# A change to a kernel

A Trainium2 kernel in raw Bass. Each change is traced through the code before it is run; then its result is given, and at the end why.

## The inputs

From the reference program:

~~~python
kernel_name = 'mk_flamingo_gated_d2_seqx_r8_ba0e2f'
~~~

The reference program's inputs, by name, type and shape:

~~~text
x: float32 [8, 56, 128]
ctx_1024: float32 [8, 1500, 128]
g_xattn: float32 [2]
g_ffn: float32 [2]
L0_ffn_w_q: float32 [128, 1024]
L0_ffn_keys: float32 [8, 32, 2, 64]
L0_ffn_w_down: float32 [8192, 128]
L0_ffn_w_up: float32 [8192, 128]
L1_xattn_Wq: float32 [128, 128]
L1_xattn_bq: float32 [128]
L1_xattn_Wk: float32 [128, 128]
L1_xattn_bk: float32 [128]
L1_xattn_Wv: float32 [128, 128]
L1_xattn_bv: float32 [128]
L1_xattn_Wo: float32 [128, 128]
L1_xattn_bo: float32 [128]
L1_ffn_W_router: float32 [128, 8]
L1_ffn_b_router: float32 [8]
L1_ffn_W1: float32 [8, 128, 512]
L1_ffn_b1: float32 [8, 512]
L1_ffn_W2: float32 [8, 512, 128]
L1_ffn_b2: float32 [8, 128]
~~~

## The kernel

This version passes the check below. Parts that the changes do not touch are left out, as marked.

~~~python
from contextlib import ExitStack
import concourse.bass as bass
from concourse import mybir
ALU = mybir.AluOpType
ACT = mybir.ActivationFunctionType
AX_X = mybir.AxisListType.X
F32 = mybir.dt.float32
BF16 = mybir.dt.bfloat16
I32 = mybir.dt.int32
U32 = mybir.dt.uint32
P = 128
BIG = 1.0e20
EPS = 1.0e-5
def view(ap, dims, offset=0):
    return bass.AP(tensor=ap.tensor, offset=ap.offset + offset, ap=[list(ap.ap[0])] + dims)
def build_gated_layers(nc, x, ctx_in, g_xattn, g_ffn, w_q, keys, w_tab, Wq, bq, Wk, bk, Wv, bv, Wo, bo,
                       W_router, b_router, W1, b1, W2, b2, out, stage=9):
    NB, NJ, D = x.shape
    NI = ctx_in.shape[1]
    TOK = NB * NJ
    LB = P // NB
    C = 100
    NS = NI // C
    assert NS * C == NI and NS < LB and D == P
    BS = LB * (NJ + NS - 2)
    STEPS = NJ + NS - 1
    PADJ = NS - 1
    JW = NJ + PADJ
    SLOT = C + 1
    PIECE = 500
    NPIECE = NI // PIECE
    SPP = PIECE // C
    TB = 5
    NTB = STEPS // TB
    assert NTB * TB == STEPS
    RING = 4
    DT_STEPS = PIECE // C
    JQ = NS * D + 3 * NS * NJ
    NHK, NK = keys.shape[0], keys.shape[1]
    FOLD = w_q.shape[1]
    NH = 16
    DH = D // NH
    HQ = NH * NJ
    NCH = -(-NI // P)
    VT, VTW = NH // 2, 2 * DH + 1
    VW = VT * VTW
    UNITS = NH // 2 * NPIECE
    PRODUCTS = ((0, 0), (0, 1), (0, 2), (1, 0), (1, 1), (2, 0))
    NPR = len(PRODUCTS) * 2 * DH
    KPIECE = 375
    KPB = NI // KPIECE
    NKP = NB * KPB
    EARLY = 12
    assert KPIECE * KPB == NI and 2 * (NKP - EARLY) <= NJ - 1
    BESIDE = [3] * 8 + [2] * (NCH * NB)
    assert 3 * 8 == UNITS and 2 * NCH == UNITS
    MAXROW_AT = 10
    NE, F = W1.shape[0], W1.shape[2]
    FC = F // P
    TT = TOK // 4
    with ExitStack() as ctx:
        def sb(name, shape, dt=F32):
            return ctx.enter_context(nc.sbuf_tensor(name, shape, dt))
        def sem(name):
            return ctx.enter_context(nc.semaphore(name))
        banks = ctx.enter_context(nc.psum_tensor("banks", [P, 8, 512], F32))
        ps = [banks[:, i, :] for i in range(8)]
        ctxT = sb("ctxT", [P, NB * NI])
        N_DIST, N_NAT, N_JUMP, N_R = NB * BS + P, RING * NS * D, NJ * C, (STEPS + 1) * SLOT
        arena = sb("arena", [P, N_DIST + N_NAT + N_JUMP + N_R])
        o_nat, o_jump, o_R = N_DIST, N_DIST + N_NAT, N_DIST + N_NAT + N_JUMP
        dist = arena[0:C, 0:N_DIST]
        nat = arena[0:C, o_nat:o_jump].rearrange("c (r s d) -> c r s d", r=RING, s=NS)
        jump = arena[:, o_jump:o_R]
        R = arena[:, o_R:]
        N_B = TB * C
        work = sb("work", [P, 10 * N_B + TB * SLOT])
        mring = work[:, 0:2 * N_B]
        dts = work[:, 2 * N_B:4 * N_B]
        wk = [[work[:, (4 + 3 * a + i) * N_B:(5 + 3 * a + i) * N_B] for i in range(3)] for a in range(2)]
        gate = work[:, 10 * N_B:]
        taken = 0
        def later(rows, n, dt=F32):
            nonlocal taken
            words = n if dt == F32 else -(-n // 2)
            ap = work[0:rows, taken:taken + words]
            taken += words
            assert taken <= 10 * N_B + TB * SLOT
            return ap if dt == F32 else ap.bitcast(dt)
# ... lines 90 to 101 left out
        key_parts = nc.dram_tensor("key_parts", (NB, 3, P, NI), BF16, kind="Internal").ap()
        query_parts = nc.dram_tensor("query_parts", (3, P, 2 * TOK), BF16, kind="Internal").ap()
        meanw = sb("meanw", [P, P])
        ones = sb("ones", [P, P])
        blk = sb("blk", [P, P])
        first = sb("first", [P, NB])
# ... lines 108 to 110 left out
        lmask = sb("lmask", [P, 4])
        twice = sb("twice", [P, C * 2])
        rowc2 = sb("rowc2", [C, NS])
        acc = sb("acc", [P, NJ])
        e_last = sb("e_last", [P, 1])
        hops = sb("hops", [P, 2, STEPS + 1])
        shf = sb("shf", [P, STEPS + 1])
        zt = mring[:, 0:NB * (NJ + 1)].rearrange("p (b j) -> p b j", b=NB)
        EB = work[0:C, 7 * N_B:7 * N_B + NB * (NJ + 1)].rearrange("c (b j) -> c b j", b=NB)
        Pm = R[0:C, 0:2 * NS * 2 * NJ].rearrange("c (r s n) -> c r s n", r=2, s=NS)
        U = work[:, 8 * N_B:8 * N_B + NB // 2 * D].rearrange("p (t d) -> p t d", d=D)
        o_am = 8 * N_B + NB // 2 * D
        A_RING = 6
        Am = work[0:C, o_am:o_am + A_RING * 2 * NJ].rearrange("c (a n) -> c a n", a=A_RING)
# ... lines 125 to 138 left out
        wqT = R[:, o_fold + 2 * FOLD:o_fold + 3 * FOLD]
        keyT = sb("keyT", [P, FOLD // 2])
        fold = sb("fold", [P, FOLD // 2])
# ... lines 142 to 153 left out
        KPW = NH // 2 * NI // 2
        kp_words = [ctxT[:, 0:KPW], ctxT[:, KPW:2 * KPW], arena[:, 0:KPW]]
        KP = [w.bitcast(BF16).rearrange("p (m i) -> p m i", m=NH // 2) for w in kp_words]
        assert KPW <= N_DIST
        QP = arena[:, o_att + 2 * HQ:o_att + 6 * HQ].bitcast(BF16).rearrange(
            "p (m b n) -> p m b n", m=NH // 2, b=NB)
        Qm = Pt.rearrange("p r n -> p (r n)")[:, 0:2 * TOK]
# ... lines 161 to 165 left out
        QS = later(P, 3 * 2 * TOK, BF16).rearrange("p (x n) -> p x n", x=3)
# ... lines 167 to 173 left out
        OAB = QS.rearrange("p x n -> p (x n)").bitcast(F32)[:, 0:2 * TOK].rearrange("p (a n) -> p a n", a=2)
# ... lines 175 to 199 left out
        s_nat2 = [sem(f"nat_again{b}") for b in range(NB)]
        s_pool = sem("pool_done")
        s_const = sem("constants_done")
        s_dve = sem("dve_done")
        s_act = sem("act_done")
        s_xT = sem("xT_transposed")
        s_xTe = sem("xT_copied")
# ... lines 207 to 227 left out
        s_where = sem("where_to_ready")
        s_jump = sem("jumps_ready")
        s_carry = sem("carries_ready")
        s_desk = sem("last_columns_deskewed")
        s_desk2 = sem("first_columns_deskewed")
        s_hit = sem("hit_ready")
        s_hop = sem("hop_ready")
        s_z = sem("hops_placed")
        s_eb = sem("hops_spread")
        s_ebc = sem("hops_spread_copied")
# ... lines 238 to 249 left out
        s_ks = sem("keys_split")
        s_kd = [sem(f"key_parts_stored{r}") for r in range(4)]
        s_kpl = [sem(f"key_parts_loaded{r}") for r in range(3)]
        s_am = sem("path_starts_ready_by_gpsimd")
        s_amv = sem("path_starts_ready_by_dve")
        s_pm = sem("path_masks_ready")
        s_qs = sem("queries_split")
        s_qd = sem("query_parts_stored")
        s_qp = sem("query_parts_laid")
        s_one = sem("ones_rows_ready")
        s_keyz = sem("key_tiles_zeroed")
        s_keys = sem("keys_loaded")
        s_foldT = sem("fold_inputs_transposed")
        s_foldc = sem("fold_inputs_copied")
        s_fold = sem("keys_folded")
        s_fold_sb = sem("folded_keys_copied")
# ... lines 266 to 310 left out
        s_fc = sem("output_copied")
        R_slot = lambda k, n, lo, cnt: view(R[:, :], [[SLOT, n], [1, cnt]], k * SLOT + lo)
        block = ctx.enter_context(nc.Block())
        @block.sync
        def _(sp):
            sp.dma_start(x_tok[:, :, :], x.rearrange("b j d -> (b j) d").rearrange("(t p) d -> p t d", t=4)
                         ).then_inc(s_x, 16)
# ... lines 318 to 326 left out
            for b in range(RING):
                sp.wait_ge(s_ct, NPIECE * (b + RING + 1))
                sp.wait_ge(s_sq, b + RING + 1)
                sp.dma_start(nat[:, b, :, :], ctx_in[b].rearrange("(s c) d -> c s d", c=C)
                             ).then_inc(s_nat2[b], 16)
            sp.wait_ge(s_dt, NTB * TB // DT_STEPS)
            for b in range(RING, NB):
                o = (b - RING) * NS * D
                sp.dma_start(dist[:, o:o + NS * D].rearrange("c (s d) -> c s d", d=D),
                             ctx_in[b].rearrange("(s c) d -> c s d", c=C)).then_inc(s_nat2[b], 16)
            sp.wait_ge(s_carry, 1)
            for lo, hi, s_d in ((NJ // 2, NJ, s_desk), (0, NJ // 2, s_desk2)):
                for s in range(LB):
                    sp.dma_start(view(jump[s:P - LB + s + 1:LB, :], [[1, (hi - lo) * C]], lo * C).rearrange(
                                     "p (j c) -> p j c", c=C),
                                 view(R[s:P - LB + s + 1:LB, :], [[SLOT, hi - lo], [1, C]], (lo + s) * SLOT + 1)
                                 ).then_inc(s_d, 16)
            sp.wait_ge(s_keyz, 1)
            sp.dma_start(wq_sb[:, :], w_q[:, :]).then_inc(s_keys, 16)
            kv = keys.rearrange("(m a) k p f -> a p k m f", a=2)
# ... lines 347 to 354 left out
            for g in range(VT):
                q, half = 32 * (g % 4), g // 4
                sp.dma_start(WoAB[q:q + r, half, :], Wo[G * g:G * g + r, :]).then_inc(s_w, 16)
                sp.dma_start(bvAB[q:q + r, half:half + 1], bv[G * g:G * g + r].rearrange("(d a) -> d a", a=1)
                             ).then_inc(s_w, 16)
            sp.dma_start(Wr[:, :], W_router[:, :]).then_inc(s_w, 16)
            sp.dma_start(brB[:, :], bass.AP(tensor=b_router.tensor, offset=0, ap=[[0, TT], [1, NE]])
                         ).then_inc(s_w, 16)
            sp.dma_start(b2s[:, :], b2.rearrange("e d -> d e"), allow_slow_non_contiguous=True).then_inc(s_w, 16)
            sp.dma_start(b1s[:, :], b1.rearrange("e (c p) -> p (e c)", p=P), allow_slow_non_contiguous=True
                         ).then_inc(s_w, 16)
            def load_key_parts(b):
                for c, (kx, _) in enumerate(PRODUCTS):
                    sp.dma_start(KP[b % 3][2 * DH * c:2 * DH * (c + 1), :, :],
                                 key_parts[b, kx].rearrange("(m r) i -> r m i", r=2 * DH)
                                 ).then_inc(s_kpl[b % 3], 16)
            for r in range(4):
                sp.wait_ge(s_kd[r], 16 * NKP // 4)
            sp.wait_ge(s_vc, NCH // 4 * NB)
            for b in range(2):
                load_key_parts(b)
            sp.wait_ge(s_qs, 1)
            sp.dma_start(query_parts.rearrange("x p n -> p x n"), QS).then_inc(s_qd, 16)
            sp.wait_ge(s_qd, 16)
            for c, (_, qx) in enumerate(PRODUCTS):
                sp.dma_start(QP[2 * DH * c:2 * DH * (c + 1), :, :, :].rearrange("r m b n -> r m (b n)"),
                             query_parts[qx].rearrange("(m r) n -> r m n", r=2 * DH)).then_inc(s_qp, 16)
            sp.wait_ge(s_otok, 4)
            load_key_parts(2)
# ... lines 384 to 394 left out
        def _(pool):
            n = 0
            def done(ins):
                nonlocal n
                n += 1
                ins.then_inc(s_pool, 1)
# ... lines 401 to 431 left out
            def where_to(k):
                pool.wait_ge(s_sgn, k + 1)
                nc.gpsimd.tensor_tensor(three(wk[k % 2][2][:, :]), view(twice1[:, :], [[0, TB], [1, C]]),
                                        three(wk[k % 2][0][:, :]), ALU.add).then_inc(s_where, 1)
            for k in range(NTB):
                if k >= 1:
                    where_to(k - 1)
                pool.wait_ge(s_scan, TB * (k + 1))
                if k >= 2:
                    pool.wait_ge(s_jump, k - 1)
# ... lines 442 to 444 left out
                nc.gpsimd.tensor_tensor(
                    three(wk[k % 2][1][:, :]), R_slot(t + 1, TB, 0, C),
                    three(mring[:, (k % 2) * TB * C:(k % 2 + 1) * TB * C]), ALU.subtract).then_inc(s_jin, 1)
            where_to(NTB - 1)
            for n in range(NKP + 1):
                if n == EARLY + 4:
                    pool.wait_ge(s_desk, 16 * LB)
                    pool.wait_ge(s_desk2, 16 * LB)
                    nc.gpsimd.memset(keyn, 0.0).then_inc(s_keyz, 1)
                if n < NKP:
                    pool.wait_ge(s_kev, n + 1)
# ... lines 456 to 462 left out
            s_t = s_tabs
            done2 = lambda ins: ins.then_inc(s_t, 1)
            pool.wait_ge(s_lane32, 1)
            done2(nc.gpsimd.tensor_scalar(mk[:, 0:1], l32[:, :], float(DH), None, ALU.is_lt))
            done2(nc.gpsimd.tensor_scalar(mk2[:, :], l32[:, :], float(2 * DH), None, ALU.is_lt))
            pool.wait_ge(s_t, 2)
            done2(nc.gpsimd.tensor_tensor(mk[:, 1:2], mk2[:, :], mk[:, 0:1], ALU.subtract))
            done2(nc.gpsimd.tensor_scalar(mku[:, :], mk2[:, :], -1.0, 1.0, ALU.mult, ALU.add))
            done2(nc.gpsimd.memset(bvAB[:, :], 0.0))
            pool.wait_ge(s_ebc, 1)
            for i in range(NB // 2 * NS):
                g, s = i // NS, i % NS
                if i % 2 == 0:
                    continue
                if i >= A_RING:
                    pool.wait_ge(s_pm, i - A_RING + 1)
                nc.gpsimd.tensor_scalar(
                    Am[:, i % A_RING, :].rearrange("c (b j) -> c b j", j=NJ), EB[:, 2 * g:2 * g + 2, 0:NJ],
                    rowc2[:, s:s + 1], None, ALU.is_le).then_inc(s_am, 1)
            pool.wait_ge(s_uT, 1)
            for r in range(4):
                pool.wait_ge(s_kd[r], 16 * NKP // 4)
            nc.gpsimd.iota(kiota, [[0, 2 * NHK], [1, NK]], base=-NK, channel_multiplier=0,
                           allow_small_or_imprecise_dtypes=True)
# ... lines 487 to 524 left out
        def _(act):
# ... lines 526 to 536 left out
            def dist_of(b):
                act.wait_ge(s_d2, b + 1)
                nc.scalar.activation(view(dist[:, :], [[JW, NS], [1, NJ]], b * BS + PADJ),
                                     dtmp[:, :].rearrange("c (s j) -> c s j", j=NJ), ACT.Sqrt
                                     ).then_inc(s_dist, 1)
# ... lines 542 to 554 left out
            def lane_distances(q):
                act.wait_ge(s_dt, q + 1)
                if q >= 2:
                    act.wait_ge(s_scan, DT_STEPS * (q - 1))
                nc.scalar.activation(dts[:, (q % 2) * PIECE:(q % 2 + 1) * PIECE], ps[q % 2][:, 0:PIECE],
                                     ACT.Copy).then_inc(s_dtc, 1)
            lane_distances(0)
            lane_distances(1)
            for k in range(NTB):
# ... lines 564 to 566 left out
                act.wait_ge(s_jin, 2 * k + 1)
                nc.scalar.activation(h[:, :], h[:, :], ACT.Sign, scale=-1.0).then_inc(s_act, 1)
                act.wait_ge(s_act, 2 * k + 1)
                nc.scalar.activation(h[:, :], h[:, :], ACT.Relu).then_inc(s_sgn, 1)
                act.wait_ge(s_jin, 2 * k + 2)
                nc.scalar.activation(g[:, :], g[:, :], ACT.Copy, scale=1.0e14, bias=1.0).then_inc(s_act, 1)
            act.wait_ge(s_jump, NTB)
            act.wait_ge(s_wk, 16 * 4)
            for n in range(NKP + 2):
                if n < NKP:
                    act.wait_ge(s_kp, n + 1)
                    if n >= 3:
# ... lines 579 to 585 left out
                if 1 <= n <= NKP:
                    m = n - 1
                    act.wait_ge(s_kr, n)
                    nc.scalar.activation(kq[:, m % 4, 1, :], kf[:, m % 3, :], ACT.Copy).then_inc(s_k2, 1)
                if n >= 2:
                    m = n - 2
                    act.wait_ge(s_ks, n - 1)
                    i = m % KPB * KPIECE
                    act.dma_start(key_parts[m // KPB, :, :, i:i + KPIECE].rearrange("x p i -> p x i"),
                                  kq[:, m % 4, :, :]).then_inc(s_kd[m % 4], 16)
            act.wait_ge(s_foldT, 1)
            nc.scalar.activation(wqT[:, 0:FOLD // 2], ps[1], ACT.Copy)
            nc.scalar.activation(wqT[:, FOLD // 2:], ps[2], ACT.Copy)
            nc.scalar.activation(keyT[:, :], ps[7], ACT.Copy).then_inc(s_foldc, 1)
            for half in range(2):
                act.wait_ge(s_ex, 2 * half + 2)
                for par in range(2):
                    nc.scalar.activation(U[64 * par:64 * par + NJ, 2 * half:2 * half + 2, :],
                                         ps[6 + half][64 * par:64 * par + NJ, 0:2 * D].rearrange(
                                             "p (t d) -> p t d", d=D), ACT.Copy).then_inc(s_u, 1)
                if half == 0:
                    act.wait_ge(s_fold, 1)
                    nc.scalar.activation(fold[:, :], ps[1], ACT.Copy).then_inc(s_fold_sb, 1)
            def deviation(k):
                act.wait_ge(s_var, k + 1)
                nc.scalar.activation(rstd[:, :], ps[0][:, 0:TOK], ACT.Sqrt, bias=epsc[:, 0:1]).then_inc(s_std, 1)
            deviation(1)
            act.wait_ge(s_xnk, 1)
# ... lines 614 to 635 left out
                def maxima_rows(b):
                    act.wait_ge(s_nmt, b + 1)
                    nc.scalar.activation(QP[NPR:NPR + 3, :, b, :], maxrows[b % 2], ACT.Copy).then_inc(s_nmc, 1)
                def head_sums(b):
                    act.wait_ge(s_pv, NCH * (b + 1))
                    if b >= 1:
                        act.wait_ge(s_ob, b)
                    nc.scalar.activation(Osb.rearrange("p a m q -> p (a m q)"), ps[6 + b % 2][:, 0:4 * NJ], ACT.Copy
                                         ).then_inc(s_oc, 1)
# ... lines 645 to 663 left out
                def hidden(i):
                    act.wait_ge(s_h, i + 1)
                    if i >= 4:
                        act.wait_ge(s_yu, i - 3)
                    nc.scalar.activation(hT[:, i % 4, :], ps[5 + i % 2][:, 0:TOK], ACT.Relu, bias=b1s[:, i:i + 1]
                                         ).then_inc(s_hc, 1)
# ... lines 670 to 691 left out
        def _(ve):
            n = 0
            def link(ins):
                nonlocal n
                n += 1
                ins.then_inc(s_dve, 1)
                ve.wait_ge(s_dve, n)
            nc.vector.memset(meanw[:, :], 1.0 / D)
            nc.vector.memset(ones[:, :], 1.0)
            nc.vector.memset(epsc[:, :], EPS)
            nc.vector.memset(e_last[:, :], 2.0 * (NI - 1))
            nc.vector.memset(view(dist[:, :], [[BS, NB], [JW, NS], [1, PADJ]]), BIG)
            nc.vector.memset(view(dist[:, :], [[BS, NB], [1, BS - NS * JW]], NS * JW), BIG)
            nc.vector.memset(dist[:, NB * BS:NB * BS + P], BIG)
            link(nc.vector.memset(gate[:, :], 1.0))
            nc.vector.memset(pad0[:, :], 0.0).then_inc(s_const, 1)
            ve.wait_ge(s_pool, 6)
            link(nc.vector.tensor_scalar(lane_i[:, :], pidx[:, :], LB - 1, None, ALU.bitwise_and))
            link(nc.vector.tensor_copy(lane[:, :], lane_i[:, :]))
            link(nc.vector.tensor_scalar(lane_i[:, :], pidx[:, :], 31, None, ALU.bitwise_and))
            nc.vector.tensor_copy(l32[:, :], lane_i[:, :]).then_inc(s_lane32, 1)
            ve.wait_ge(s_lane32, 1)
# ... lines 714 to 726 left out
            ve.wait_ge(s_dve, n)
            nc.vector.tensor_scalar(twice1[:, :], view(twice[:, :], [[2, C]]), -1.0, None, ALU.add
                                    ).then_inc(s_const, 1)
            def layernorm(k):
                ve.wait_ge(s_mean, k + 1)
                link(nc.vector.tensor_tensor(xc[:, :], xT[:, :], ps[0][:, 0:TOK], ALU.subtract))
                nc.vector.tensor_tensor(xsq[:, :], xc[:, :], xc[:, :], ALU.mult).then_inc(s_cen, 1)
                ve.wait_ge(s_std, k + 1)
                link(nc.vector.reciprocal(rstd[:, :], rstd[:, :]))
                nc.vector.tensor_tensor(xnT[:, :], xc[:, :], rstd[:, :], ALU.mult).then_inc(s_xn, 1)
                ve.wait_ge(s_xn, k + 1)
# ... lines 738 to 742 left out
            def d2_of(b):
                ve.wait_ge(s_dot, b + 1)
                ve.wait_ge(s_ab, b + 1)
                if b >= 1:
                    ve.wait_ge(s_dist, b)
                for part, (lo, hi) in enumerate(((0, 8), (8, NS))):
                    bank = ps[4 + 2 * (b % 2) + part]
                    last = nc.vector.tensor_tensor(dtmp[:, lo * NJ:hi * NJ], bank[0:C, 0:(hi - lo) * NJ],
                                                   absum[:, b % 2, lo * NJ:hi * NJ], ALU.add)
                link(last)
                nc.vector.tensor_scalar(dtmp[:, :], dtmp[:, :], 0.0, None, ALU.max).then_inc(s_d2, 1)
# ... lines 754 to 763 left out
            def memory_layer():
# ... lines 765 to 784 left out
                def down(t):
                    ve.wait_ge(s_gath[t], 16 * NHK)
                    link(nc.vector.tensor_tensor(pr, gath[:, t, :, 0:D], x_tok[:, t, :].unsqueeze(1).broadcast_to(
                        [TT, NHK, D]), ALU.mult))
                    nc.vector.tensor_reduce(hcol[:, t, :], pr, AX_X, ALU.add).then_inc(s_hcol, 1)
                    ve.wait_ge(s_hcol, t + 1)
                def up(t):
                    ve.wait_ge(s_gelu, t + 1)
                    link(nc.vector.tensor_tensor(hcol[:, t, :], hcol[:, t, :], score[:, t, :], ALU.mult))
                    link(nc.vector.tensor_tensor(pr, gath[:, t, :, D:], hcol[:, t, :].unsqueeze(2).broadcast_to(
                        [TT, NHK, D]), ALU.mult))
                    nc.vector.tensor_reduce(x_tok[:, t, :], view(prod[0:TT, :], [[1, D], [D, NHK]]), AX_X, ALU.add
                                            ).then_inc(s_otok, 1)
                    ve.wait_ge(s_otok, t + 1)
# ... lines 799 to 804 left out
                nc.vector.scalar_tensor_tensor(out=xT[:, :], in0=ps[0][:, 0:TOK], scalar=gt[:, 2:3],
                                               in1=xT[:, :], op0=ALU.mult, op1=ALU.add).then_inc(s_xr, 1)
                ve.wait_ge(s_xr, 2)
            def attention_layer():
# ... lines 809 to 811 left out
                q1 = ps[1][:, 0:TOK].rearrange("p (b q) -> p b q", q=NJ)
                nc.vector.tensor_scalar(q4[:, :, 0, :], q1, cols[:, 0:1], hm[:, 0:1], ALU.add, ALU.mult)
                link(nc.vector.tensor_scalar(q4[:, :, 1, :], q1, cols[:, 0:1], hm[:, 1:2], ALU.add, ALU.mult))
                link(nc.vector.tensor_copy(QS[:, 0, :], Qm))
                link(nc.vector.tensor_tensor(Qm, Qm, QS[:, 0, :], ALU.subtract))
                link(nc.vector.tensor_copy(QS[:, 1, :], Qm))
                nc.vector.tensor_tensor(QS[:, 2, :], Qm, QS[:, 1, :], ALU.subtract).then_inc(s_qs, 1)
                def reduce_scores(b, u):
                    k = b * UNITS + u
                    ve.wait_ge(s_s1, k + 1)
                    nc.vector.tensor_reduce(mx3[:, b % 2, u // NPIECE, u % NPIECE:u % NPIECE + 1],
                                            ps[k % (6 if b == 0 else 2)][0:2 * NJ, 0:PIECE], AX_X, ALU.max
                                            ).then_inc(s_mx, 1)
# ... lines 825 to 863 left out
                def chained(ins):
                    nonlocal n
                    n += 1
                    ins.then_inc(s_dve, 1)
# ... lines 868 to 934 left out
            def jumps(k):
                t = k * TB
                h, g, w = wk[k % 2]
                ve.wait_ge(s_act, 2 * k + 2)
                link(nc.vector.tensor_tensor(g[:, :], g[:, :], h[:, :], ALU.is_gt))
                ve.wait_ge(s_where, k + 1)
                nc.vector.tensor_tensor(R_slot(t, TB, 1, C), g[:, :].rearrange("p (t c) -> p t c", c=C),
                                        w[:, :].rearrange("p (t c) -> p t c", c=C), ALU.mult).then_inc(s_jump, 1)
# ... lines 943 to 976 left out
                                         shf[:, 0:STEPS - 1].unsqueeze(2), lmask[:, 0:1], None, ALU.mult))
            for k in range(NTB):
                v = R[:, k * TB * SLOT:(k + 1) * TB * SLOT]
                last = nc.vector.tensor_tensor_scan(v, gate[:, :], v, 0.0, ALU.mult, ALU.max)
            last.then_inc(s_carry, 1)
            nc.vector.memset(zt, 0.0)
            nc.vector.memset(U, 0.0)
            ve.wait_ge(s_desk, 16 * LB)
            for j in range(NJ - 1, 0, -1):
                if j < NJ - 1:
                    ve.wait_ge(s_hop, NJ - 1 - j)
                if j == NJ // 2 - 1:
                    ve.wait_ge(s_desk2, 16 * LB)
                e = e_last[:, 0:1] if j == NJ - 1 else ps[4][:, j + 1:j + 2]
                nc.vector.scalar_tensor_tensor(
                    out=mring[:, 6 * C:8 * C].rearrange("p (c k) -> p c k", k=2),
                    in0=twice[:, :].rearrange("p (c k) -> p c k", k=2), scalar=e,
                    in1=view(jump[:, :], [[1, C], [0, 2]], j * C),
                    op0=ALU.is_equal, op1=ALU.mult, accum_out=acc[:, j:j + 1]).then_inc(s_hit, 1)
            ve.wait_ge(s_hop, NJ - 1)
            nc.vector.tensor_tensor(zt[:, :, 1:NJ], ps[4][:, 1:NJ].unsqueeze(1).broadcast_to([P, NB, NJ - 1]),
                                    first[:, :].unsqueeze(2).broadcast_to([P, NB, NJ - 1]), ALU.mult)
            nc.vector.tensor_scalar(zt[:, :, NJ:NJ + 1], first[:, :].unsqueeze(2), 2.0 * (NI - 1), None, ALU.mult
                                    ).then_inc(s_z, 1)
            ve.wait_ge(s_eb, 1)
            nc.vector.tensor_copy(EB[:, :, :], ps[5][0:C, 0:NB * (NJ + 1)].rearrange(
                "c (b j) -> c b j", b=NB)).then_inc(s_ebc, 1)
            ve.wait_ge(s_ebc, 1)
            def path_starts(i):
                g, s = i // NS, i % NS
                if i >= A_RING:
                    ve.wait_ge(s_pm, i - A_RING + 1)
                nc.vector.tensor_scalar(
                    Am[:, i % A_RING, :].rearrange("c (b j) -> c b j", j=NJ), EB[:, 2 * g:2 * g + 2, 0:NJ],
                    rowc2[:, s:s + 1], None, ALU.is_le).then_inc(s_amv, 1)
            path_starts(0)
            for i in range(NB // 2 * NS):
                g, s = i // NS, i % NS
                if i % 2 == 0 and i + 2 < NB // 2 * NS:
                    path_starts(i + 2)
                if s == 0 and g >= 2:
                    ve.wait_ge(s_ex, g - 1)
                if i % 2:
                    ve.wait_ge(s_am, i // 2 + 1)
                else:
                    ve.wait_ge(s_amv, i // 2 + 1)
                nc.vector.scalar_tensor_tensor(
                    out=Pm[:, g % 2, s, :].rearrange("c (b j) -> c b j", j=NJ),
                    in0=EB[:, 2 * g:2 * g + 2, 1:NJ + 1], scalar=rowc2[:, s:s + 1],
                    in1=Am[:, i % A_RING, :].rearrange("c (b j) -> c b j", j=NJ), op0=ALU.is_ge, op1=ALU.mult
                    ).then_inc(s_pm, 1)
            ve.wait_ge(s_uT, 1)
            ve.wait_ge(s_gate, 1)
# ... lines 1030 to 1049 left out
        def _(pe):
# ... lines 1051 to 1056 left out
            def layernorm_sums(k):
                nc.tensor.matmul(ps[0][:, 0:TOK], meanw[:, :], xT[:, :], start=True, stop=True
                                 ).then_inc(s_mean, 1)
                pe.wait_ge(s_cen, k + 1 + (k > 0))
                nc.tensor.matmul(ps[0][:, 0:TOK], meanw[:, :], xsq[:, :], start=True, stop=True
                                 ).then_inc(s_var, 1)
# ... lines 1063 to 1066 left out
            def dots(b):
                pe.wait_ge(s_ctA, (NPIECE - 1) * (b + 1))
                pe.wait_ge(s_ctV, b + 1)
                if b >= 2:
                    pe.wait_ge(s_d2, b - 1)
                for s in range(NS):
                    bank, o = (ps[4 + 2 * (b % 2)], s) if s < 8 else (ps[5 + 2 * (b % 2)], s - 8)
                    last = nc.tensor.matmul(bank[0:C, o * NJ:(o + 1) * NJ],
                                            ctxT[:, b * NI + s * C:b * NI + (s + 1) * C],
                                            xm2[:, b * NJ:(b + 1) * NJ], start=True, stop=True)
                last.then_inc(s_dot, 1)
# ... lines 1078 to 1102 left out
            pe.wait_ge(s_wk, 16 * 4)
            def keys_of(n, part):
                if n >= 3 and part == 0:
                    pe.wait_ge(s_kev, n - 2)
                lo, hi = (0, KPIECE // 2) if part == 0 else (KPIECE // 2, KPIECE)
                ins = nc.tensor.matmul(ps[1 + n % 3][:, lo:hi], Wk_sb[:, :],
                                       ctxT[:, n * KPIECE + lo:n * KPIECE + hi], start=True, stop=True)
                if part == 1:
                    ins.then_inc(s_kp, 1)
            pe.wait_ge(s_dtc, NTB)
            for n in range(EARLY):
                keys_of(n, 0)
                keys_of(n, 1)
            for j in range(NJ - 1, 0, -1):
                pe.wait_ge(s_hit, NJ - j)
                nc.tensor.matmul(ps[4][:, j:j + 1], blk[:, :], acc[:, j:j + 1], start=True, stop=True
                                 ).then_inc(s_hop, 1)
                i = NJ - 1 - j
                if i < 2 * (NKP - EARLY):
                    keys_of(EARLY + i // 2, i % 2)
            pe.wait_ge(s_z, 1)
            nc.tensor.matmul(ps[5][0:C, 0:NB * (NJ + 1)], ones[:, 0:C],
                             zt[:, :, :].rearrange("p b j -> p (b j)"), start=True, stop=True).then_inc(s_eb, 1)
            pe.wait_ge(s_keys, 16 * 5)
            pe.wait_ge(s_kev, NKP)
            for c in range(8):
                nc.tensor.transpose(ps[1 + c // 4][:, (c % 4) * P:(c % 4 + 1) * P], wq_sb[:, c * P:(c + 1) * P],
                                    ident[:, :])
            for c in range(8):
                last = nc.tensor.transpose(ps[7][:, c * 2 * NK:(c + 1) * 2 * NK], keyn[:, c, :],
                                           ident[0:2 * NK, 0:2 * NK])
            last.then_inc(s_foldT, 1)
            for g in range(NB // 2):
                pe.wait_ge(s_pm, NS * (g + 1))
# ... lines 1137 to 1208 left out
                def maxima_to_rows(b):
                    pe.wait_ge(s_np, b + 1)
                    if b >= 2:
                        pe.wait_ge(s_ob, b - 1)
                    for pair in range(NH // 2):
                        last = nc.tensor.transpose(maxrows[b % 2][:, pair, :], npart[:, pair, :],
                                                   identb[0:2 * NJ, 0:2 * NJ])
                    last.then_inc(s_nmt, 1)
# ... lines 1217 to 1278 left out
                def hidden(i):
                    e, c = i // FC, i % FC
                    if i >= 2:
                        pe.wait_ge(s_hc, i - 1)
                    nc.tensor.matmul(ps[5 + i % 2][:, 0:TOK], W1s[:, e, c * P:(c + 1) * P], xnT[:, :],
                                     start=True, stop=True).then_inc(s_h, 1)
                def output(i):
                    e, c = i // FC, i % FC
                    pe.wait_ge(s_hc, i + 1)
                    if c == 0 and e >= 2:
                        pe.wait_ge(s_yc, e - 1)
                    nc.tensor.matmul(ps[7 if e % 2 else 0][:, 0:TOK], W2s[:, i, :], hT[:, i % 4, :],
                                         start=(c == 0), stop=(c == FC - 1)).then_inc(s_yu, 1)
# ... lines 1292 to 1317 left out
_INS = ["x", "ctx_1024", "g_xattn", "g_ffn", "L0_ffn_w_q", "L0_ffn_keys", "w_tab",
# ... lines 1319 to 1321 left out
def kernel(**inputs):
# ... lines 1323 to 1329 left out
    for name in _INS:
        a = np.ascontiguousarray(laid[name])
        arrays[f"in_{name}"] = a
        args.append(nc.dram_tensor(f"in_{name}", a.shape, mybir.dt.from_np(a.dtype), kind="ExternalInput").ap())
    shape = np.asarray(inputs["x"]).shape
    args.append(nc.dram_tensor("out_x", shape, mybir.dt.float32, kind="ExternalOutput").ap())
# ... lines 1336 to 1339 left out
~~~

## The check

Each version is built for the chip and then run in the instruction-level simulator with its race detector on. The run must end, and the outputs must be finite and agree with the reference within bounds. A version can fail by a data race, a semaphore race, a deadlock, NaN or inf, wrong values, a read of memory that it has not written, or a refusal by the build. The simulator fills memory that was never written with NaN and refuses most reads of bytes that still belong to an earlier tile.

## Change 1, to the kernel above

~~~diff
--- before.py
+++ after.py
@@ -6,6 +6,7 @@
 AX_X = mybir.AxisListType.X
 F32 = mybir.dt.float32
 BF16 = mybir.dt.bfloat16
+F16 = mybir.dt.float16
 I32 = mybir.dt.int32
 U32 = mybir.dt.uint32
 P = 128
@@ -23,6 +24,8 @@
     NS = NI // C
     assert NS * C == NI and NS < LB and D == P
     BS = LB * (NJ + NS - 2)
+    assert NI <= 2048
+    OFF = float(NI)
     STEPS = NJ + NS - 1
     PADJ = NS - 1
     JW = NJ + PADJ
@@ -72,6 +75,9 @@
         dist = arena[0:C, 0:N_DIST]
         nat = arena[0:C, o_nat:o_jump].rearrange("c (r s d) -> c r s d", r=RING, s=NS)
         jump = arena[:, o_jump:o_R]
+        jslot = arena[:, o_jump:o_jump + STEPS * C // 2].bitcast(F16)
+        o_jcol = o_jump + STEPS * C // 2
+        jcol = arena[:, o_jcol:o_jcol + NJ * C // 2].bitcast(F16)
         R = arena[:, o_R:]
         N_B = TB * C
         work = sb("work", [P, 10 * N_B + TB * SLOT])
@@ -111,7 +117,9 @@
         lmask = sb("lmask", [P, 4])
         twice = sb("twice", [P, C * 2])
         rowc2 = sb("rowc2", [C, NS])
-        acc = sb("acc", [P, NJ])
+        rowc21 = sb("rowc21", [C, NS])
+        acc = sb("acc", [P, NJ], F16)
+        blk16 = sb("blk16", [P, P], F16)
         e_last = sb("e_last", [P, 1])
         hops = sb("hops", [P, 2, STEPS + 1])
         shf = sb("shf", [P, STEPS + 1])
@@ -200,6 +208,7 @@
         s_nat2 = [sem(f"nat_again{b}") for b in range(NB)]
         s_pool = sem("pool_done")
         s_const = sem("constants_done")
+        s_blk = sem("lanes_of_a_batch_in_float16")
         s_dve = sem("dve_done")
         s_act = sem("act_done")
         s_xT = sem("xT_transposed")
@@ -228,6 +237,7 @@
         s_where = sem("where_to_ready")
         s_jump = sem("jumps_ready")
         s_carry = sem("carries_ready")
+        s_j16 = sem("jumps_in_float16")
         s_desk = sem("last_columns_deskewed")
         s_desk2 = sem("first_columns_deskewed")
         s_hit = sem("hit_ready")
@@ -250,8 +260,7 @@
         s_ks = sem("keys_split")
         s_kd = [sem(f"key_parts_stored{r}") for r in range(4)]
         s_kpl = [sem(f"key_parts_loaded{r}") for r in range(3)]
-        s_am = sem("path_starts_ready_by_gpsimd")
-        s_amv = sem("path_starts_ready_by_dve")
+        s_am = sem("path_starts_ready")
         s_pm = sem("path_masks_ready")
         s_qs = sem("queries_split")
         s_qd = sem("query_parts_stored")
@@ -334,12 +343,11 @@
                 o = (b - RING) * NS * D
                 sp.dma_start(dist[:, o:o + NS * D].rearrange("c (s d) -> c s d", d=D),
                              ctx_in[b].rearrange("(s c) d -> c s d", c=C)).then_inc(s_nat2[b], 16)
-            sp.wait_ge(s_carry, 1)
+            sp.wait_ge(s_j16, NTB)
             for lo, hi, s_d in ((NJ // 2, NJ, s_desk), (0, NJ // 2, s_desk2)):
                 for s in range(LB):
-                    sp.dma_start(view(jump[s:P - LB + s + 1:LB, :], [[1, (hi - lo) * C]], lo * C).rearrange(
-                                     "p (j c) -> p j c", c=C),
-                                 view(R[s:P - LB + s + 1:LB, :], [[SLOT, hi - lo], [1, C]], (lo + s) * SLOT + 1)
+                    lanes = slice(s, P - LB + s + 1, LB)
+                    sp.dma_start(jcol[lanes, lo * C:hi * C], jslot[lanes, (lo + min(s, NS - 1)) * C:(hi + min(s, NS - 1)) * C]
                                  ).then_inc(s_d, 16)
             sp.wait_ge(s_keyz, 1)
             sp.dma_start(wq_sb[:, :], w_q[:, :]).then_inc(s_keys, 16)
@@ -373,10 +381,11 @@
             sp.wait_ge(s_vc, NCH // 4 * NB)
             for b in range(2):
                 load_key_parts(b)
-            sp.wait_ge(s_qs, 1)
-            sp.dma_start(query_parts.rearrange("x p n -> p x n"), QS).then_inc(s_qd, 16)
-            sp.wait_ge(s_qd, 16)
-            for c, (_, qx) in enumerate(PRODUCTS):
+            for part in range(3):
+                sp.wait_ge(s_qs, part + 1)
+                sp.dma_start(query_parts[part], QS[:, part, :]).then_inc(s_qd, 16)
+            for c, (_, qx) in sorted(enumerate(PRODUCTS), key=lambda product: product[1][1]):
+                sp.wait_ge(s_qd, 16 * (qx + 1))
                 sp.dma_start(QP[2 * DH * c:2 * DH * (c + 1), :, :, :].rearrange("r m b n -> r m (b n)"),
                              query_parts[qx].rearrange("(m r) n -> r m n", r=2 * DH)).then_inc(s_qp, 16)
             sp.wait_ge(s_otok, 4)
@@ -469,16 +478,6 @@
             done2(nc.gpsimd.tensor_tensor(mk[:, 1:2], mk2[:, :], mk[:, 0:1], ALU.subtract))
             done2(nc.gpsimd.tensor_scalar(mku[:, :], mk2[:, :], -1.0, 1.0, ALU.mult, ALU.add))
             done2(nc.gpsimd.memset(bvAB[:, :], 0.0))
-            pool.wait_ge(s_ebc, 1)
-            for i in range(NB // 2 * NS):
-                g, s = i // NS, i % NS
-                if i % 2 == 0:
-                    continue
-                if i >= A_RING:
-                    pool.wait_ge(s_pm, i - A_RING + 1)
-                nc.gpsimd.tensor_scalar(
-                    Am[:, i % A_RING, :].rearrange("c (b j) -> c b j", j=NJ), EB[:, 2 * g:2 * g + 2, 0:NJ],
-                    rowc2[:, s:s + 1], None, ALU.is_le).then_inc(s_am, 1)
             pool.wait_ge(s_uT, 1)
             for r in range(4):
                 pool.wait_ge(s_kd[r], 16 * NKP // 4)
@@ -570,6 +569,10 @@
                 nc.scalar.activation(h[:, :], h[:, :], ACT.Relu).then_inc(s_sgn, 1)
                 act.wait_ge(s_jin, 2 * k + 2)
                 nc.scalar.activation(g[:, :], g[:, :], ACT.Copy, scale=1.0e14, bias=1.0).then_inc(s_act, 1)
+            for k in range(NTB):
+                act.wait_ge(s_carry, k + 1)
+                nc.scalar.activation(jslot[:, k * TB * C:(k + 1) * TB * C].rearrange("p (t c) -> p t c", c=C),
+                                     R_slot(k * TB, TB, 1, C), ACT.Copy, bias=-OFF).then_inc(s_j16, 1)
             act.wait_ge(s_jump, NTB)
             act.wait_ge(s_wk, 16 * 4)
             for n in range(NKP + 2):
@@ -593,19 +596,32 @@
                     i = m % KPB * KPIECE
                     act.dma_start(key_parts[m // KPB, :, :, i:i + KPIECE].rearrange("x p i -> p x i"),
                                   kq[:, m % 4, :, :]).then_inc(s_kd[m % 4], 16)
-            act.wait_ge(s_foldT, 1)
-            nc.scalar.activation(wqT[:, 0:FOLD // 2], ps[1], ACT.Copy)
-            nc.scalar.activation(wqT[:, FOLD // 2:], ps[2], ACT.Copy)
-            nc.scalar.activation(keyT[:, :], ps[7], ACT.Copy).then_inc(s_foldc, 1)
-            for half in range(2):
+            def path_starts(g):
+                for s in range(NS):
+                    i = g * NS + s
+                    if i >= A_RING:
+                        act.wait_ge(s_pm, i - A_RING + 1)
+                    nc.scalar.activation(Am[:, i % A_RING, :].rearrange("c (b j) -> c b j", j=NJ),
+                                         EB[:, 2 * g:2 * g + 2, 0:NJ], ACT.Relu, scale=-1.0,
+                                         bias=rowc21[:, s:s + 1]).then_inc(s_am, 1)
+            def path_sums(half):
                 act.wait_ge(s_ex, 2 * half + 2)
                 for par in range(2):
                     nc.scalar.activation(U[64 * par:64 * par + NJ, 2 * half:2 * half + 2, :],
                                          ps[6 + half][64 * par:64 * par + NJ, 0:2 * D].rearrange(
                                              "p (t d) -> p t d", d=D), ACT.Copy).then_inc(s_u, 1)
-                if half == 0:
-                    act.wait_ge(s_fold, 1)
-                    nc.scalar.activation(fold[:, :], ps[1], ACT.Copy).then_inc(s_fold_sb, 1)
+            act.wait_ge(s_ebc, 1)
+            path_starts(0)
+            act.wait_ge(s_foldT, 1)
+            nc.scalar.activation(wqT[:, 0:FOLD // 2], ps[1], ACT.Copy)
+            nc.scalar.activation(wqT[:, FOLD // 2:], ps[2], ACT.Copy)
+            nc.scalar.activation(keyT[:, :], ps[7], ACT.Copy).then_inc(s_foldc, 1)
+            for g in range(1, NB // 2):
+                path_starts(g)
+            path_sums(0)
+            act.wait_ge(s_fold, 1)
+            nc.scalar.activation(fold[:, :], ps[1], ACT.Copy).then_inc(s_fold_sb, 1)
+            path_sums(1)
             def deviation(k):
                 act.wait_ge(s_var, k + 1)
                 nc.scalar.activation(rstd[:, :], ps[0][:, 0:TOK], ACT.Sqrt, bias=epsc[:, 0:1]).then_inc(s_std, 1)
@@ -699,7 +715,7 @@
             nc.vector.memset(meanw[:, :], 1.0 / D)
             nc.vector.memset(ones[:, :], 1.0)
             nc.vector.memset(epsc[:, :], EPS)
-            nc.vector.memset(e_last[:, :], 2.0 * (NI - 1))
+            nc.vector.memset(e_last[:, :], 2.0 * (NI - 1) - OFF)
             nc.vector.memset(view(dist[:, :], [[BS, NB], [JW, NS], [1, PADJ]]), BIG)
             nc.vector.memset(view(dist[:, :], [[BS, NB], [1, BS - NS * JW]], NS * JW), BIG)
             nc.vector.memset(dist[:, NB * BS:NB * BS + P], BIG)
@@ -707,6 +723,7 @@
             nc.vector.memset(pad0[:, :], 0.0).then_inc(s_const, 1)
             ve.wait_ge(s_pool, 6)
             link(nc.vector.tensor_scalar(lane_i[:, :], pidx[:, :], LB - 1, None, ALU.bitwise_and))
+            nc.vector.tensor_scalar(rowc21[:, :], rowc2[:, :], 1.0, None, ALU.add)
             link(nc.vector.tensor_copy(lane[:, :], lane_i[:, :]))
             link(nc.vector.tensor_scalar(lane_i[:, :], pidx[:, :], 31, None, ALU.bitwise_and))
             nc.vector.tensor_copy(l32[:, :], lane_i[:, :]).then_inc(s_lane32, 1)
@@ -727,6 +744,9 @@
             ve.wait_ge(s_dve, n)
             nc.vector.tensor_scalar(twice1[:, :], view(twice[:, :], [[2, C]]), -1.0, None, ALU.add
                                     ).then_inc(s_const, 1)
+            ve.wait_ge(s_const, 3)
+            nc.vector.tensor_scalar(twice[:, :], twice[:, :], -OFF, None, ALU.add)
+            nc.vector.tensor_copy(blk16[:, :], blk[:, :]).then_inc(s_blk, 1)
             def layernorm(k):
                 ve.wait_ge(s_mean, k + 1)
                 link(nc.vector.tensor_tensor(xc[:, :], xT[:, :], ps[0][:, 0:TOK], ALU.subtract))
@@ -812,9 +832,11 @@
                 q1 = ps[1][:, 0:TOK].rearrange("p (b q) -> p b q", q=NJ)
                 nc.vector.tensor_scalar(q4[:, :, 0, :], q1, cols[:, 0:1], hm[:, 0:1], ALU.add, ALU.mult)
                 link(nc.vector.tensor_scalar(q4[:, :, 1, :], q1, cols[:, 0:1], hm[:, 1:2], ALU.add, ALU.mult))
-                link(nc.vector.tensor_copy(QS[:, 0, :], Qm))
+                nc.vector.tensor_copy(QS[:, 0, :], Qm).then_inc(s_qs, 1)
+                ve.wait_ge(s_qs, 1)
                 link(nc.vector.tensor_tensor(Qm, Qm, QS[:, 0, :], ALU.subtract))
-                link(nc.vector.tensor_copy(QS[:, 1, :], Qm))
+                nc.vector.tensor_copy(QS[:, 1, :], Qm).then_inc(s_qs, 1)
+                ve.wait_ge(s_qs, 2)
                 nc.vector.tensor_tensor(QS[:, 2, :], Qm, QS[:, 1, :], ALU.subtract).then_inc(s_qs, 1)
                 def reduce_scores(b, u):
                     k = b * UNITS + u
@@ -977,8 +999,7 @@
                                          shf[:, 0:STEPS - 1].unsqueeze(2), lmask[:, 0:1], None, ALU.mult))
             for k in range(NTB):
                 v = R[:, k * TB * SLOT:(k + 1) * TB * SLOT]
-                last = nc.vector.tensor_tensor_scan(v, gate[:, :], v, 0.0, ALU.mult, ALU.max)
-            last.then_inc(s_carry, 1)
+                nc.vector.tensor_tensor_scan(v, gate[:, :], v, 0.0, ALU.mult, ALU.max).then_inc(s_carry, 1)
             nc.vector.memset(zt, 0.0)
             nc.vector.memset(U, 0.0)
             ve.wait_ge(s_desk, 16 * LB)
@@ -991,39 +1012,27 @@
                 nc.vector.scalar_tensor_tensor(
                     out=mring[:, 6 * C:8 * C].rearrange("p (c k) -> p c k", k=2),
                     in0=twice[:, :].rearrange("p (c k) -> p c k", k=2), scalar=e,
-                    in1=view(jump[:, :], [[1, C], [0, 2]], j * C),
+                    in1=view(jcol, [[1, C], [0, 2]], j * C),
                     op0=ALU.is_equal, op1=ALU.mult, accum_out=acc[:, j:j + 1]).then_inc(s_hit, 1)
             ve.wait_ge(s_hop, NJ - 1)
-            nc.vector.tensor_tensor(zt[:, :, 1:NJ], ps[4][:, 1:NJ].unsqueeze(1).broadcast_to([P, NB, NJ - 1]),
-                                    first[:, :].unsqueeze(2).broadcast_to([P, NB, NJ - 1]), ALU.mult)
+            nc.vector.scalar_tensor_tensor(
+                out=zt[:, :, 1:NJ], in0=ps[4][:, 1:NJ].unsqueeze(1).broadcast_to([P, NB, NJ - 1]), scalar=OFF,
+                in1=first[:, :].unsqueeze(2).broadcast_to([P, NB, NJ - 1]), op0=ALU.add, op1=ALU.mult)
             nc.vector.tensor_scalar(zt[:, :, NJ:NJ + 1], first[:, :].unsqueeze(2), 2.0 * (NI - 1), None, ALU.mult
                                     ).then_inc(s_z, 1)
             ve.wait_ge(s_eb, 1)
             nc.vector.tensor_copy(EB[:, :, :], ps[5][0:C, 0:NB * (NJ + 1)].rearrange(
                 "c (b j) -> c b j", b=NB)).then_inc(s_ebc, 1)
             ve.wait_ge(s_ebc, 1)
-            def path_starts(i):
-                g, s = i // NS, i % NS
-                if i >= A_RING:
-                    ve.wait_ge(s_pm, i - A_RING + 1)
-                nc.vector.tensor_scalar(
-                    Am[:, i % A_RING, :].rearrange("c (b j) -> c b j", j=NJ), EB[:, 2 * g:2 * g + 2, 0:NJ],
-                    rowc2[:, s:s + 1], None, ALU.is_le).then_inc(s_amv, 1)
-            path_starts(0)
             for i in range(NB // 2 * NS):
                 g, s = i // NS, i % NS
-                if i % 2 == 0 and i + 2 < NB // 2 * NS:
-                    path_starts(i + 2)
                 if s == 0 and g >= 2:
                     ve.wait_ge(s_ex, g - 1)
-                if i % 2:
-                    ve.wait_ge(s_am, i // 2 + 1)
-                else:
-                    ve.wait_ge(s_amv, i // 2 + 1)
+                ve.wait_ge(s_am, i + 1)
                 nc.vector.scalar_tensor_tensor(
                     out=Pm[:, g % 2, s, :].rearrange("c (b j) -> c b j", j=NJ),
                     in0=EB[:, 2 * g:2 * g + 2, 1:NJ + 1], scalar=rowc2[:, s:s + 1],
-                    in1=Am[:, i % A_RING, :].rearrange("c (b j) -> c b j", j=NJ), op0=ALU.is_ge, op1=ALU.mult
+                    in1=Am[:, i % A_RING, :].rearrange("c (b j) -> c b j", j=NJ), op0=ALU.is_ge, op1=ALU.min
                     ).then_inc(s_pm, 1)
             ve.wait_ge(s_uT, 1)
             ve.wait_ge(s_gate, 1)
@@ -1110,12 +1119,13 @@
                 if part == 1:
                     ins.then_inc(s_kp, 1)
             pe.wait_ge(s_dtc, NTB)
+            pe.wait_ge(s_blk, 1)
             for n in range(EARLY):
                 keys_of(n, 0)
                 keys_of(n, 1)
             for j in range(NJ - 1, 0, -1):
                 pe.wait_ge(s_hit, NJ - j)
-                nc.tensor.matmul(ps[4][:, j:j + 1], blk[:, :], acc[:, j:j + 1], start=True, stop=True
+                nc.tensor.matmul(ps[4][:, j:j + 1], blk16[:, :], acc[:, j:j + 1], start=True, stop=True
                                  ).then_inc(s_hop, 1)
                 i = NJ - 1 - j
                 if i < 2 * (NKP - EARLY):
~~~

### Trace

1. Hunks in order.
- F16, `OFF = float(NI)`, and `assert NI <= 2048`.
- `jslot` and `jcol`: fp16 views from `o_jump`.
- `rowc21`, `blk16` and fp16 `acc`.
- Semaphores `s_blk` and `s_j16` added; `s_amv` gone.
- SP: the deskew reads `jslot`, writes `jcol` and waits on `s_j16`.
- SP: query parts are stored one by one on `s_qd`.
- Pool: path starts removed.
- ACT: fp16 copies of R, and path starts by Relu.
- DVE: `e_last`, `rowc21`, shifted `twice`, `blk16`, three `s_qs` increments, `s_carry` per scan, fp16 hits, `zt` with +OFF, and masks with min.
- PE: waits on `s_blk` and uses `blk16`.

2. Sizes. `3 * 8 == UNITS` gives NPIECE = 3, so NI = 1500 and NS = 15. `NS < LB` with KPB = 4 and `2 * (NKP - EARLY) <= NJ - 1` fits NB = 8, LB = 16, NKP = 32 and NJ ≥ 41. STEPS is NJ + 14. The assert on NI holds.

3. Does `jcol` fit? `jslot` takes 50(NJ+14) words and `jcol` 50·NJ, together 100·NJ + 700. The jump area has 100·NJ, so `jcol` runs 700 words into R, which is still inside arena. Those words hold the last 14 columns. The deskew waits `s_j16` for NTB, so every ACT read of R is complete, and every scan before it. Later writers near there: Pm starts at R word 0, but DVE writes it after `ve.wait_ge(s_hop, NJ - 1)`, when all hits are done. `wqT` lives at `o_fold + 2 * FOLD`. The fold inputs are transposed while Pm may already be written, so they have to lie beyond Pm's 60·NJ words, well above 700. `o_fold` itself is in lines left out. Nothing printed collides.

4. Deskew indices. Slot t holds R words 1..100 of that slot, and lane s needs slot j + s. For s = 0 the source is lo·C..hi·C. For s = 14 it ends at (NJ+14)·C, exactly STEPS·C. For s = 15 the min gives 14 again: a lane past the context, finite values, no hit. Each piece is written: k = 0 covers slots 0..4 after `s_carry` 1, and the last ends at STEPS.

5. Are the numbers exact in fp16? Jumps run 0..2998, or to 3198 in lane 15; less 1500 gives -1500..1698, integers under 2048. `e_last` is 1498, which is 2998 - 1500. `twice` is shifted by the same OFF after `twice1` reads it. One lane of a batch matches and contributes value - 1500, the others zero; `blk16` sums them, so the next scalar is in the same shifted scale. `zt` adds 1500 and masks by `first`. The values agree.

6. Operands. `acc` in fp16 with `blk16` in fp16 makes a matched matmul pair writing fp32 PSUM. The hit takes its scalar from PSUM and its tensors from SBUF. The accumulator output is fp16; whether a builder check objects to that is not something the Trainium skill says. The sum has at most one nonzero term, so the value itself is safe.

7. Who writes `rowc2` before `rowc21` reads it? The read follows `ve.wait_ge(s_pool, 6)`, but the writer is in lines left out. `ve.wait_ge(s_const, 3)` has two printed increments; others may be in lines left out. Both stay undecided. `blk16` is published by `s_blk`, and PE waits for it before any hop.

8. Masks. Relu(2·row + 1 - E) is at least 1 for E ≤ 2·row and 0 for integer E above. The min with the is_ge result is then 0 or 1, the same as the old product. `Am` slot i % 6 is rewritten only after `s_pm` reaches i - 5, so mask i - 6 is done. At i = 6 that is `s_pm` 1.

9. Can ACT deadlock? path_starts(0) waits `s_ebc`, then `s_pm` up to 9 at i = 14; DVE gets there with `s_am` 1..9. `s_foldT` needs `s_kev` and `s_keys`, both earlier. path_starts(3) ends on `s_pm` 54, and DVE at i = 45 needs `s_ex` 2. The old ACT code itself waited for `s_ex` 2 before `s_u` or `s_fold_sb`, so PE can reach it without them. `s_foldc` now comes after path_starts(0), which does not need PE beyond `s_eb`. The early carry waits precede the key loop; PE is held in its first keys on `s_kev`, but the printed carry scans run on DVE without it. No cycle appears.

10. The removed `s_amv` waits leave with their increments. Pool's remaining `s_uT` wait is untouched.

11. The query parts. DVE raises `s_qs` to 1, 2 and 3 after QS parts 0, 1 and 2, and its own waits at 1 and 2 order the subtracts. SP does:
`for part in range(3): sp.wait_ge(s_qs, part + 1)` and then `sp.dma_start(query_parts[part], QS[:, part, :]).then_inc(s_qd, 16)`.
No wait on `s_qd` sits between these, so three stores can be in flight, all adding to one semaphore.

12. What does `sp.wait_ge(s_qd, 16 * (qx + 1))` prove? The sorted loop first takes the products with qx = 0, waiting for 16 of an eventual 48. The Trainium skill's DMA page says a transfer's increment arrives as separate engine completions, that completion is not FIFO per issuing engine, and that two in-flight DMAs sharing one semaphore let a wait pass before the first has landed. For example, 10 engine increments of part 0 and 6 of part 1 make 16. The load of `query_parts[0]` then starts while part 0 is still being stored.

13. Does another line order it? The `s_qs` waits concern DVE writes, not the stores; same-queue issue does not order completion, as the same page warns. The same holds for 32 with part 2 in flight. Only qx = 2 waits for the full 48. The old code had one store and one wait for 16, with no ambiguity. In the printed code, other DMA semaphores with several transfers in flight are either per slot (`s_nat2[b]`, `s_kd[r]`) or waited at their total (`s_desk` at 16·LB, `s_keys` at 16·5). This wait is of a different kind: different increments can meet it.

14. Weighing. The arithmetic, the `jcol` overrun and the ACT reordering close on printed lines. `rowc2`, the `s_const` count and the fp16 accumulator remain small open risks. The fault found is the partial-count wait on `s_qd`, present on every schedule as an ambiguous wait; the DRAM race on `query_parts` is its consequence. The forecast is a semaphore race, with a pass possible only if the simulator treats stores of one queue as completing in order.

Verdict before the run: it fails with a semaphore race (chance of passing: 27 in 100).

### Result

The version failed with a semaphore race.

~~~text
SemaphoreRace: SP (I-176) waits for semaphore $180 query_parts_stored >= 16, which can be met by SP (I-170) (incremented it to 16) and also by SP (I-174) (incremented it to 48): on hardware the wait may pass after either.
~~~

## Trying a fix

Steps 11 to 13 found it: I-170, to 16, and I-174, to 48, are the first and last stores on `s_qd`; I-176 is the wait for 16. Each store must follow its predecessor's full count; waits inside the loop supply that without new semaphores.

~~~diff
--- before.py
+++ after.py
@@ -384,4 +384,6 @@
             for part in range(3):
                 sp.wait_ge(s_qs, part + 1)
+                if part:
+                    sp.wait_ge(s_qd, 16 * part)
                 sp.dma_start(query_parts[part], QS[:, part, :]).then_inc(s_qd, 16)
             for c, (_, qx) in sorted(enumerate(PRODUCTS), key=lambda product: product[1][1]):
~~~

Store 1 is issued only after 16 and store 2 only after 32, so later increments are ordered after the counts that the waits for 16 and 32 take. The loads of parts 0 and 1 can still overlap store 2. SP waits only for its own stores, so no cycle arises. The remaining risks are a left-out wait on `s_qd` or `s_qs` that kept an old count, or a later fault that the message hid. Chance of passing: 80 in 100.

The patched version passed the check.

The run confirms that the two added waits remove the race on `s_qd`; it was simulated, not run on a chip. The patch cures the fault but adds more order than needed: "Each store must follow its predecessor's full count" is too strong, since one semaphore per store would serve. It gives up overlap among the three stores. The later loads and their partial waits stay as the change wrote them.

## Why change 1 failed

The deciding rule is in the Trainium skill's DMA page: each engine adds its own +1, completion is not FIFO per issuing engine, and a wait on a shared semaphore can pass before the DMA it was meant for has landed. Before the change there was one store and one wait for its full 16. By that page a chip could load stale query parts into QP (not run).

The trace in hindsight. The forecast was right. Steps 11 to 13 decided it. One sentence of step 6 is too broad: the hit takes its scalar from PSUM only for j below NJ - 1, and the first hit takes `e_last`, which is in SBUF. The forecast does not rest on it. Recounted: 100·NJ + 700 words for `jslot` plus `jcol`, `s_pm` 9 at i = 14, and 54 at i = 59 all hold.

The patched version keeps the fp16 `acc`, `rowc21`, the `s_const` wait for 3 and the `jcol` overrun, and it passed. So the doubts of steps 3, 6 and 7 did not show as faults in this check, though the left-out lines behind them cannot be read here. Step 4's claim that lane 15 gives no hit, step 5's jump range and step 9's claim that the scans run without PE rest partly on lines left out.

To carry over. When one DMA is split into several that share a semaphore, check each wait below the final total: unless every later DMA is ordered after that wait or after the increments that it counts, a partial count does not show that the earlier DMAs have landed, even on one queue. A wait between the DMAs gives that order; a semaphore for each DMA does without it.
